# A change to a kernel

A Trainium2 kernel in raw Bass. Each change is traced through the code before it is run; then its result is given, and at the end why.

## The inputs

From the reference program:

~~~python
kernel_name = 'mk_xattn_ffn_d4_seqx_r8_5d6018'
~~~

The reference program's inputs, by name, type and shape:

~~~text
x: float32 [2, 512, 128]
ctx_768: float32 [2, 77, 96]
mask_BxS_bf1: bool [2, 512]
mask_BxS2_bf1: bool [2, 77]
mask_BxS2_bk0: bool [2, 77]
L0_xattn_Wq: float32 [128, 128]
L0_xattn_Wk: float32 [96, 128]
L0_xattn_Wv: float32 [96, 128]
L0_xattn_W_film_in: float32 [128, 256]
L0_xattn_b_film_in: float32 [256]
L0_xattn_W_film_out: float32 [128, 256]
L0_xattn_b_film_out: float32 [256]
L0_xattn_g_norm_in: float32 [128]
L0_xattn_b_norm_in: float32 [128]
L0_xattn_g_norm_out: float32 [128]
L0_xattn_b_norm_out: float32 [128]
L0_xattn_g_ffn: float32 [128]
L0_xattn_b_ffn: float32 [128]
L0_xattn_W1: float32 [128, 512]
L0_xattn_b1: float32 [512]
L0_xattn_W2: float32 [512, 128]
L0_xattn_b2: float32 [128]
L0_xattn_log_dt: float32 [128]
L0_xattn_A_re: float32 [128, 64]
L0_xattn_A_im: float32 [128, 64]
L0_xattn_C_re: float32 [128, 64]
L0_xattn_C_im: float32 [128, 64]
L0_xattn_D_skip: float32 [128]
L0_xattn_mod_gate: float32 []
L0_ffn_Wq: float32 [128, 1024]
L0_ffn_bq: float32 [1024]
L0_ffn_Wk: float32 [128, 1024]
L0_ffn_bk: float32 [1024]
L0_ffn_Wv: float32 [128, 1024]
L0_ffn_bv: float32 [1024]
L0_ffn_Wr: float32 [128, 16]
L0_ffn_br: float32 [16]
L0_ffn_Wo: float32 [256, 128]
L0_ffn_bo: float32 [128]
L1_xattn_Wq: float32 [128, 128]
L1_xattn_Wk: float32 [128, 96]
L1_xattn_Wv: float32 [128, 96]
L1_xattn_Wo: float32 [128, 128]
L1_ffn_signatures_raw: float32 [64, 128]
L1_ffn_knot_values: float32 [8]
L1_ffn_temperature: float32 [1]
L1_ffn_compress_w1: float32 [128, 32]
L1_ffn_compress_b1: float32 [32]
L1_ffn_compress_w2: float32 [32, 2]
L1_ffn_compress_b2: float32 [2]
L1_ffn_spline_w1: float32 [64, 2, 16]
L1_ffn_spline_b1: float32 [64, 16]
L1_ffn_spline_w2: float32 [64, 16, 1]
L1_ffn_spline_b2: float32 [64, 1]
L1_ffn_directions: float32 [64, 128]
L1_ffn_norm_gamma: float32 [128]
L1_ffn_norm_beta: float32 [128]
L1_ffn_output_scale: float32 [1]
L2_xattn_ln_x_g: float32 [96]
L2_xattn_ln_x_b: float32 [96]
L2_xattn_ln_l_g: float32 [128]
L2_xattn_ln_l_b: float32 [128]
L2_xattn_qn_g: float32 [64]
L2_xattn_kn_g: float32 [64]
L2_xattn_Wq: float32 [128, 128]
L2_xattn_Wkv: float32 [256, 96]
L2_xattn_Wlkv: float32 [256, 128]
L2_xattn_Wo: float32 [128, 128]
L2_xattn_bo: float32 [128]
L2_ffn_router_w: float32 [8, 128]
L2_ffn_expert_bias: float32 [8]
L2_ffn_w1: float32 [8, 256, 128]
L2_ffn_w3: float32 [8, 256, 128]
L2_ffn_w2: float32 [8, 128, 256]
L2_ffn_sw1: float32 [2, 256, 128]
L2_ffn_sw3: float32 [2, 256, 128]
L2_ffn_sw2: float32 [2, 128, 256]
L3_xattn_Wq: float32 [128, 1024]
L3_xattn_Wk: float32 [96, 1024]
L3_xattn_Wv: float32 [96, 1024]
L3_xattn_Wo: float32 [1024, 128]
L3_xattn_bo: float32 [128]
L3_ffn_W_fc: float32 [512, 128]
L3_ffn_ln_w: float32 [512]
L3_ffn_ln_b: float32 [512]
L3_ffn_W_proj: float32 [128, 512]
~~~

## The kernel

This version passes the check below. Parts that the changes do not touch are left out, as marked.

~~~python
import numpy as np
import concourse.bass as bass
from concourse import mybir
from contextlib import ExitStack
F32 = mybir.dt.float32
U32 = mybir.dt.uint32
I32 = mybir.dt.int32
U8 = mybir.dt.uint8
ALU = mybir.AluOpType
ACT = mybir.ActivationFunctionType
AX = mybir.AxisListType
P = 128
NB, S, D = 2, 512, 128
NT = NB * S // P
TB = S // P
NC, DC = 77, 96
TOK = NB * S
# ... lines 18 to 21 left out
NTL, TPC, NCL, GRID, CMP, KN = 64, 8, 8, 16, 32, 8
TABW = 2 * GRID + GRID + GRID + 1 + D
H2, D2 = 2, 64
# ... lines 25 to 56 left out
FOLD3 = ((0, 1), (1, 3), (3, 7), (7, 8))
def program(nc, A, out):
    ctx = ExitStack()
    with ctx:
        def sb(name, *shape, dt=F32):
            return ctx.enter_context(nc.sbuf_tensor(name, list(shape), dt))
        def sem(name):
            return ctx.enter_context(nc.semaphore(name))
        bank = [ctx.enter_context(nc.psum_tensor(f"bank{i}", [P, 512], F32)) for i in range(8)]
# ... lines 66 to 73 left out
        packed, loaded, V = {}, {}, {}
# ... lines 75 to 78 left out
        for k in PACKS:
# ... lines 80 to 87 left out
            at = 0
# ... lines 89 to 91 left out
        X = sb("X", P, NT, D)
        xn = sb("xn", P, NT, D)
        xnT = sb("xnT", P, TOK)
        tmp = sb("tmp", P, NT, D)
        tmp2 = sb("tmp2", P, NT, D)
        stats = sb("stats", P, NT, 6)
        mv = sb("mv", P, NT, 2)
        rstd = sb("rstd", P, NT)
        rtmp = sb("rtmp", P, NT)
        masks8 = sb("masks8", P, 2, NB, NC, dt=U8)
        tmask8 = sb("tmask8", P, NT, dt=U8)
        maskb = sb("maskb", P, 2, NB, NC)
        tmask = sb("tmask", P, NT)
        ident = V["ident"]
        x_loaded, masks_loaded = sem("x_loaded"), sem("masks_loaded")
        loaded["cols"] = (x_loaded, 16 * (1 + P // LA))
        dve_step, act_step, pool_step = sem("dve_step"), sem("act_step"), sem("pool_step")
        ln_moments, ln_rstd, ln_done = sem("ln_moments"), sem("ln_rstd"), sem("ln_done")
        ln_turned, ln_T = sem("ln_turned"), sem("ln_T")
        avg1_mm = sem("avg1_mm")
        row_added = sem("row_added")
# ... lines 113 to 117 left out
        l1f_act = sem("l1f_act")
# ... lines 119 to 129 left out
            def link(self, ins):
                self.n += 1
                ins.then_inc(self.s, 1)
                self.eng.wait_ge(self.s, self.n)
        def bc(col, *shape):
            while len(col.shape) < len(shape):
                col = col.unsqueeze(len(col.shape))
            return col.broadcast_to(list(shape))
        def bm(row, n):
            return row.unsqueeze(1).broadcast_to([row.shape[0], n, row.shape[1]])
        def halves():
            return [slice(b * TB, (b + 1) * TB) for b in range(NB)]
        def vec_aggregate(b):
            for t in range(b * TB, (b + 1) * TB):
                ins = nc.vector.bn_aggr(mv[:, t, :], stats[:, t, :])
            ins.then_inc(ln_moments, 1)
        def vec_moments(st, src, which=range(NB)):
            for b in which:
                for t in range(b * TB, (b + 1) * TB):
                    ins = nc.vector.bn_stats(stats[:, t, :], src[:, t, :])
                st.link(ins)
                vec_aggregate(b)
        def vec_tile_moments(st, src, t):
            st.link(nc.vector.bn_stats(stats[:, t, :], src[:, t, :]))
            ins = nc.vector.bn_aggr(mv[:, t, :], stats[:, t, :])
            if t % TB == TB - 1:
                ins.then_inc(ln_moments, 1)
        def pool_rstd(pool, st, i):
            for b, r in enumerate(halves()):
# ... lines 159 to 164 stand in the diff
                for t in range(b * TB, (b + 1) * TB):
                    nc.vector.tensor_scalar(dst[:, t, :], src[:, t, :], mv[:, t, 0:1], rstd[:, t:t + 1],
# ... lines 167 to 179 stand in the diff
        ROW_ADDED = (1, 3)
        x_final, heads_act = sem("x_final"), sem("heads_act")
        def pool_add_row(pool, row, after):
            pool.wait_ge(ln_done, after)
            nc.gpsimd.tensor_tensor(X[:], X[:], bm(row, NT), ALU.add).then_inc(row_added, 1)
        def pe_turn(pe, done, before, src, which=range(NB), banks=(0, 1)):
            for t in range(which[0] * TB, (which[-1] + 1) * TB):
                pe.wait_ge(done, before + t + 1)
                ins = nc.tensor.transpose(bank[banks[t // TB]][:, (t % TB) * P:(t % TB + 1) * P], src[:, t, :], ident)
                if t % TB == TB - 1:
                    ins.then_inc(ln_turned, 1)
        def pe_spin(into, n, width=P):
            for _ in range(n):
                nc.tensor.matmul(bank[into][:, 0:width], ident, packed["ctx"][:, 0:width], start=True, stop=True)
        def act_turned(act, n, scale=None, bias=None, which=range(NB), banks=(0, 1)):
            for b in which:
                act.wait_ge(ln_turned, NB * n + b + 1)
                dst = xnT[:, b * S:(b + 1) * S]
                if scale is None:
                    ins = nc.scalar.copy(dst, bank[banks[b]][:])
                elif bias is None:
                    ins = nc.scalar.activation(dst, bank[banks[b]][:], ACT.Copy, scale=scale)
                else:
                    ins = nc.scalar.activation(dst, bank[banks[b]][:], ACT.Identity, scale=scale, bias=bias)
                ins.then_inc(ln_T, 1)
# ... lines 205 to 226 left out
        xt = sb("xt", P, NT, D)
# ... lines 228 to 251 left out
        def sync_loads(sp):
            sp.dma_start(packed["cols"][:], A["cols"]).then_inc(loaded["cols"][0], 16)
            for g, r in enumerate(quarters()):
                sp.dma_start(X[r].rearrange("p (b q) d -> p b q d", b=NB), tokens(A["x"], g)).then_inc(x_loaded, 16)
            sp.dma_start(packed["ctx"][:], A["ctx"]).then_inc(loaded["ctx"][0], 16)
            sp.dma_start(packed["s4"][:], A["s4"]).then_inc(loaded["s4"][0], 16)
            sp.dma_start(masks8[:], A["masks"].partition_broadcast(P)).then_inc(masks_loaded, 16)
            sp.dma_start(tmask8[:], A["tmask"]).then_inc(masks_loaded, 16)
            sp.dma_start(packed["rows"][:], A["rows"].rearrange("a n -> (a n)").partition_broadcast(P)).then_inc(loaded["rows"][0], 16)
# ... lines 261 to 264 left out
            for k in ("l3f", "l1", "ffn0", "small0", "l2"):
                sp.dma_start(packed[k][:], A[k]).then_inc(loaded[k][0], 16)
            sp.wait_ge(s4_vec, V_GS)
            sp.dma_start(packed["dft"][:], A["dft"]).then_inc(loaded["dft"][0], 16)
            sp.wait_ge(y_mm, 2 * NB)
            sp.dma_start(packed["head0"], A["head0"]).then_inc(loaded["head0"][0], 16)
            sp.wait_ge(ff_out, NB)
            for k in ("moe", "l3"):
                sp.dma_start(packed[k], A[k]).then_inc(loaded[k][0], 16)
# ... lines 274 to 286 left out
        def act_ctx0(act):
            act.wait_ge(ctx0_mm, 1)
            nc.scalar.copy(kT0[:], bank[2][:, 0:NB * NC]).then_inc(ctx0_copy, 1)
            act.wait_ge(ctx0_mm, 2)
            nc.scalar.copy(vT0[:], bank[3][:, 0:NB * NC]).then_inc(ctx0_copy, 1)
            for h in range(H0):
                act.wait_ge(ctx0_mm, 3 + h)
                nc.scalar.copy(f0[:, :, h, :], bank[4 + h][:, 0:NB * NC].rearrange("p (b k) -> p b k", b=NB)).then_inc(ctx0_copy, 1)
        def act_vfilm(act):
            act.wait_ge(consts_set, 1)
            for b in range(NB):
                act.wait_ge(ctx0_mm, 3 + H0 + b)
                nc.scalar.copy(vfilm[0:NC, b, :], bank[6 + b][0:NC, :]).then_inc(ctx0_copy, 1)
        def pe_scores0(pe):
            for t in range(NT):
                if t == 0:
                    pe.wait_ge(ctx0_copy, 2 + H0)
                if t % TB == 0:
                    pe.wait_ge(ln_T, t // TB + 1)
# ... lines 306 to 313 left out
        def act_scores0(act, tiles):
            for t in tiles:
                act.wait_ge(s0_mm, t + 1)
                nc.scalar.copy(s0[:, t], bank[2 + t % 4][:, 0:H0 * NC].rearrange("p (h k) -> p h k", h=H0)).then_inc(s0_copy, 1)
# ... lines 318 to 377 left out
        def act_film(act, g):
            for t in GROUPS[g]:
                act.wait_ge(film_mm, 2 * (t + 1))
                src, dst = bank[6 + t % 2], film[t // TB][:, t % TB]
# ... lines 382 to 459 left out
        def pool_s4_gains(pool, st):
            L = st.link
# ... lines 462 to 489 left out
        def pool_s4(pool, st):
            G, L = nc.gpsimd, st.link
# ... lines 492 to 587 left out
        def pe_dft_x(pe, b, chunks):
            pe.wait_ge(*loaded["dft"])
            for q4 in chunks:
                pe.wait_ge(xk_ready, b * TB + q4 + 1)
                for j in range(4):
                    for c, m in enumerate(("cos", "sin")):
                        at = (j % 2) * 2 * D + c * D
# ... lines 595 to 599 left out
        def pe_dft_k(pe):
            pe.wait_ge(*loaded["dft"])
            pe.wait_ge(kern_act, 4)
            for j in range(4):
                for c, m in enumerate(("cos", "sin")):
                    at = (j % 2) * 2 * D + c * D
# ... lines 606 to 627 left out
        def act_dft(act):
            act.wait_ge(dft_mm, 1)
            for j in range(4):
                ins = nc.scalar.activation(kf[:, j].rearrange("p c d -> p (c d)"), bank[2 + j // 2][:, (j % 2) * 2 * D:(j % 2 + 1) * 2 * D], ACT.Copy,
                                           scale=V["wf"][:, j:j + 1])
# ... lines 633 to 972 left out
        def pool_bias(pool, i, row, ready):
            pool.wait_ge(ln_done, NT * (i + 1))
            nc.gpsimd.tensor_tensor(tmp[:], X[:], bm(row, NT), ALU.add).then_inc(ready, 1)
# ... lines 976 to 1057 left out
            nc.gpsimd.tensor_tensor(r1[:], vr1[:], V["half"][:, 0:NB], ALU.pow).then_inc(r1_ready, 1)
        def vec_l1x(dve, st):
# ... lines 1060 to 1076 left out
            Vv.tensor_tensor(mx1[:].rearrange("p (b q) -> p b q", b=NB), mx1[:].rearrange("p (b q) -> p b q", b=NB),
                             bc(r1[:], P, NB, TB), ALU.mult).then_inc(l1x_vec, 1)
# ... lines 1079 to 1098 left out
        got = part(arenaB, 5632, NT, TABW)
# ... lines 1100 to 1103 left out
        comp = sb("comp", P, NT, 2)
        hh1, hx1 = part(arenaB, 9032, NT, GRID), part(arenaB, 9160, NT, GRID)
        mag = sb("mag", P, NT)
# ... lines 1107 to 1121 left out
        def pe_l1f(pe):
            pe.wait_ge(sig_ready, 1)
            for b in range(NB):
                pe.wait_ge(ln_T, NB * 4 + b + 1)
# ... lines 1126 to 1129 left out
            for b in range(NB):
                nc.tensor.matmul(bank[4 + b][0:CMP, :], V["cw1"], xnT[:, b * S:(b + 1) * S], start=True, stop=True).then_inc(l1f_pe, 1)
            pe.wait_ge(l1f_act, 1 + NB)
# ... lines 1133 to 1146 left out
            for b in range(NB):
                pe.wait_ge(l1f_act, 6 + b)
# ... lines 1149 to 1154 left out
            pe.wait_ge(l1f_act, NT // 2 + 7)
            pe_fold3(pe, *FOLD3[2])
        def act_l1f(act):
            act.wait_ge(l1f_vec, 1)
            nc.scalar.activation(sg, sc1[:, :, 0:NCL], ACT.Exp, scale=-1.0).then_inc(l1f_act, 1)
            for b in range(NB):
                act.wait_ge(l1f_pe, b + 3)
                nc.scalar.activation(hT1[:, b * S:(b + 1) * S], bank[4 + b][0:CMP, :], ACT.Gelu, bias=V["cb1"][0:CMP]).then_inc(l1f_act, 1)
            act.wait_ge(l1f_vec, 2)
            nc.scalar.activation(comp[:], comp[:], ACT.Tanh).then_inc(l1f_act, 1)
            act.wait_ge(l1f_vec, 3)
            nc.scalar.activation(sg, cand, ACT.Exp, scale=-1.0).then_inc(l1f_act, 1)
            act_fold3(act, *FOLD3[0])
            act_fold3(act, *FOLD3[1])
            for b in range(NB):
                act.wait_ge(l1f_pe, 6 + b)
                nc.scalar.copy(ohT[:, b * S:(b + 1) * S], bank[b][0:NTL, :]).then_inc(l1f_act, 1)
            for b in range(NB):
                for m in range(b * TB // 2, (b + 1) * TB // 2):
                    act.wait_ge(l1f_pe, 8 + m)
                    nc.scalar.copy(got[:, 2 * m:2 * m + 2, :], bank[2 + m][:, 0:2 * TABW].rearrange("p (k n) -> p k n", k=2)).then_inc(l1f_act, 1)
# ... lines 1176 to 1201 left out
        def vec_l1f(dve, st):
# ... lines 1203 to 1208 left out
            dve.wait_ge(l1f_act, 1)
            vec_gates(st)
            dve.wait_ge(l1f_pe, 5)
            Vv.tensor_tensor(comp[:], bank[6][:, 0:2 * NT].rearrange("p (t c) -> p t c", c=2), bm(V["cb2"], NT), ALU.add).then_inc(l1f_vec, 1)
            first_best(st, ga, b81, ocl)
            for t in range(NT):
                ins = Vv.tensor_tensor(oh1[:, t].rearrange("p (c j) -> p c j", c=NCL), sc1[:, t, NCL:NG].rearrange("p (c j) -> p c j", c=NCL),
                                       bc(ocl[:, t], P, NCL, TPC), ALU.mult)
            st.link(ins)
            Vv.tensor_reduce(cand, oh1[:].rearrange("p t (c j) -> p t j c", c=NCL), AX.X, ALU.add).then_inc(l1f_vec, 1)
            dve.wait_ge(l1f_act, 5)
            vec_gates(st)
            first_best(st, ga, b81, osl)
            for r in halves():
# ... lines 1223 to 1256 stand in the diff
        KL = S
        cn2 = sb("cn2", NC, NB, DC)
        stc, mvc, rdc = sb("stc", NC, NB, 6), sb("mvc", NC, NB, 2), sb("rdc", NC, NB)
        cnT2 = sb("cnT2", DC, NB * NC)
        kvc = sb("kvc", NC, NB, 2 * D)
        sqc, ssc = part(diag[:].rearrange("p i h c -> p (i h c)"), 0, NB, D)[0:NC], sb("ssc", NC, NB, H2)
        kcT = sb("kcT", P, NB, NC)
        qkv2 = part(arenaB, 0, NT, 3 * D)
        sq2 = part(arenaB, 3072, NT, 2 * D)
        qT2, kT2 = part(arenaB, 5120, TOK), part(arenaB, 6144, TOK)
        pb2 = part(arenaB, 7168, 2, H2, KL)
        pc2 = sb("pc2", P, 2, H2, NC)
        sc2 = [part(v[:].rearrange("p t d -> p (t d)"), 0, TB * H2, NC) for v in (xt, xn)]
        pT2 = part(arenaB, 3072, 2, H2, KL)
        pcT2 = part(tmp2[:].rearrange("p t d -> p (t d)"), 0, 2, H2 * P)
        rb2, oT2 = part(tmp2[:].rearrange("p t d -> p (t d)"), 512, 2, P), part(tmp2[:].rearrange("p t d -> p (t d)"), 768, 2, P)
# ... lines 1273 to 1279 stand in the diff
            sem(f"{n}") for n in ("a2_mm", "a2_max", "a2_shift", "a2_exp", "a2_cexp", "a2_turned", "p2_dve", "p2_act", "pc2_act", "pv2_mm", "oT2_ready", "wo2_mm", "x2_added"))
        def vec_c2_moments(dve, st):
            dve.wait_ge(*loaded["l2"])
# ... lines 1283 to 1289 left out
        def pool_c2_rstd(pool, st):
            pool.wait_ge(c2_stats, 1)
            st.link(nc.gpsimd.tensor_scalar(rdc[:], mvc[:, :, 1], 1e-5, None, ALU.add))
            nc.gpsimd.tensor_tensor(rdc[:], rdc[:], V["half"][0:NC, 0:NB], ALU.pow).then_inc(c2_powers, 1)
        def vec_c2_norm(dve, st):
# ... lines 1295 to 1300 left out
            nc.vector.tensor_tensor(cn2[:], cn2[:], bm(V["lnx_b"][0:NC], NB), ALU.add).then_inc(c2_scaled, 1)
        def pe_c2(pe):
# ... lines 1303 to 1305 left out
            ins.then_inc(c2_mm, 1)
            pe.wait_ge(c2_copy, 1)
            for b in range(NB):
                ins = nc.tensor.matmul(bank[5][0:NC, b * 2 * D:(b + 1) * 2 * D], cnT2[:, b * NC:(b + 1) * NC], V["wkvT"][0:DC], start=True, stop=True)
            ins.then_inc(c2_mm, 1)
        def act_c2(act):
            act.wait_ge(c2_mm, 1)
            nc.scalar.copy(cnT2[:], bank[4][0:DC, 0:NB * NC]).then_inc(c2_copy, 1)
            act.wait_ge(c2_mm, 2)
            nc.scalar.copy(kvc[:], bank[5][0:NC, :].rearrange("p (b n) -> p b n", b=NB)).then_inc(c2_copy, 1)
        def vec_c2_squares(dve, st):
            dve.wait_ge(c2_copy, 2)
            st.link(nc.vector.tensor_tensor(sqc[:], kvc[:, :, 0:D], kvc[:, :, 0:D], ALU.mult))
            nc.vector.tensor_reduce(ssc[:].rearrange("p b h -> p (b h)"), sqc[:].rearrange("p b (h c) -> p (b h) c", h=H2), AX.X, ALU.add).then_inc(c2_stats, 1)
        def pool_c2_inv(pool, st):
            pool.wait_ge(c2_stats, 2)
            st.link(nc.gpsimd.tensor_scalar(ssc[:], ssc[:], 1.0 / D2, 1e-16, ALU.mult, ALU.max))
            nc.gpsimd.tensor_tensor(ssc[:].rearrange("p b h -> p (b h)"), ssc[:].rearrange("p b h -> p (b h)"),
                                    V["half"][0:NC, 0:NB * H2], ALU.pow).then_inc(c2_powers, 1)
        def vec_c2_scale(dve):
            dve.wait_ge(c2_powers, 2)
            for b in range(NB):
                kk = kvc[:, b, 0:D].rearrange("p (h c) -> p h c", h=H2)
                ins = nc.vector.tensor_tensor(kk, kk, bc(ssc[:, b], NC, H2, D2), ALU.mult)
            ins.then_inc(c2_scaled, 1)
        def pe_c2_keys(pe):
            pe.wait_ge(c2_scaled, 2)
            for b in range(NB):
                ins = nc.tensor.transpose(bank[5][:, b * NC:(b + 1) * NC], kvc[:, b, 0:D], ident[0:NC, 0:NC])
            ins.then_inc(c2_mm, 1)
# ... lines 1336 to 1410 stand in the diff
                    if n:
                        pe.wait_ge(a2_exp, H2 * (n - 1) + 1)
                    for h in range(H2):
                        r = slice(D2 * h, D2 * (h + 1))
# ... lines 1415 to 1426 stand in the diff
                        ins = nc.tensor.matmul(other[D2 * h:D2 * (h + 1), AT_R], ri2[:, t, h:h + 1].broadcast_to([P, D2]), ident, start=True, stop=True)
                    ins.then_inc(rb_mm, 1)
                    pe.wait_ge(p2_dve, t + 1)
# ... lines 1430 to 1432 left out
                    for k in range(TB + 1):
                        for h in range(H2):
                            if k < TB:
                                v, p = qkv2[:, t // TB * TB + k, 2 * D + h * D2:2 * D + (h + 1) * D2], pT2[:, t % 2, h, k * P:(k + 1) * P]
# ... lines 1437 to 1446 left out
                if 0 <= t < NT:
# ... lines 1448 to 1450 left out
                    for h in range(H2):
                        pe.wait_ge(a2_exp, H2 * t + h + 1)
                        for k in range(TB):
                            ins = nc.tensor.transpose(bank[3 + h][:, k * P:(k + 1) * P], pb2[:, t % 2, h, k * P:(k + 1) * P], ident)
                        ins.then_inc(a2_turned, 1)
                    pe.wait_ge(a2_cexp, t + 1)
# ... lines 1457 to 1473 stand in the diff
                        dve.wait_ge(a2_mm, H2 * n + h + 1)
# ... lines 1475 to 1480 stand in the diff
                    st.link(Vv.tensor_reduce(rsb[:, t], pc2[:, t % 2], AX.X, ALU.add))
                    st.link(Vv.tensor_tensor(rsa[:, t], rsa[:, t], rsb[:, t], ALU.add))
                    Vv.reciprocal(ri2[:, t], rsa[:, t]).then_inc(rinv_ready, 1)
# ... lines 1484 to 1491 left out
                if 0 <= t < NT:
                    if t == 0:
                        dve.wait_ge(row_added, 4)
# ... lines 1495 to 1510 left out
        def act_attend2(act):
            for n in range(NT + 2):
                t = n - 2
                if 0 <= t < NT:
# ... lines 1515 to 1517 left out
                    nc.scalar.copy(rb2[:, t % 2, :], bank[6 + (t + 1) % 2][:, AT_R]).then_inc(rb_copy, 1)
                if n < NT:
# ... lines 1520 to 1522 left out
                    for h in range(H2):
# ... lines 1524 to 1528 left out
                if 0 <= t < NT:
                    act.wait_ge(a2_turned, 3 * t + 2)
                    if t >= 2:
                        act.wait_ge(pv2_mm, t - 1)
# ... lines 1533 to 1544 stand in the diff
        e2x, wa, wb = sb("e2x", P, NT), sb("wa", P, NT), sb("wb", P, NT)
        cw, cwb = sb("cw", P, NT, NE), sb("cwb", P, NT, NE)
        hid2 = part(arenaB, 6528, 2, 2, S)
        xt_flat = xt[:].rearrange("p t d -> p (t d)")
# ... lines 1549 to 1556 left out
        def pe_moe(pe):
            for n in range(4 * NX + 2):
                if n == 0:
                    pe.wait_ge(ln_T, NB * 6 + 1)
                    pe.wait_ge(*loaded["moe"])
                if n == 2:
                    pe_turn(pe, ln_done, NT * 8, xn, [1], TURN8)
                    pe.wait_ge(ln_T, NB * 6 + 2)
# ... lines 1565 to 1568 left out
                if n < 4 * NX:
# ... lines 1570 to 1573 left out
                    nc.tensor.matmul(bank[n % 2][:], w[:, c * P:(c + 1) * P], xnT[:, b * S:(b + 1) * S], start=True, stop=True).then_inc(up_mm, 1)
# ... lines 1575 to 1602 left out
        def pool_moe(pool):
            pool.wait_ge(lg_diff, 1)
            nc.gpsimd.tensor_tensor(e2x[:], V["euler"].broadcast_to([P, NT]), e2x[:], ALU.pow).then_inc(lg_exp, 1)
# ... lines 1606 to 1680 left out
        kv3_mm, kv3_copy, f3_mm, f3_copy, vw3_out, vw3_in = sem("kv3_mm"), sem("kv3_copy"), sem("f3_mm"), sem("f3_copy"), [sem("vw3_out_even"), sem("vw3_out_odd")], sem("vw3_in")
        s3_mm, s3_max, s3_exp, s3_norm, s3_turned, pT3_act, pT3_dve, y3_mm, x3_added = (
            sem(n) for n in ("s3_mm", "s3_max", "s3_exp", "s3_norm", "s3_turned", "pT3_act", "pT3_dve", "y3_mm", "x3_added"))
        def pe_fold3(pe, first, last):
            for n in range(first, last + 1):
# ... lines 1686 to 1692 left out
                if c >= first:
                    cc = slice(c * P, (c + 1) * P)
                    pe.wait_ge(kv3_copy, 2 * c + 2)
                    if c:
                        pe.wait_ge(f3_copy, 4 * c)
# ... lines 1698 to 1706 left out
        def act_fold3(act, first, last):
            for n in range(first, last + 1):
                if n < last:
                    act.wait_ge(kv3_mm, 2 * n + 1)
                    if n >= 2:
                        act.wait_ge(f3_mm, 4 * (n - 1))
                    nc.scalar.copy(k3[:, n % 2, :], bank[2][:, 0:NB * NC]).then_inc(kv3_copy, 1)
                    act.wait_ge(kv3_mm, 2 * n + 2)
                    nc.scalar.copy(v3[:, n % 2, :], bank[3][:, 0:NB * NC]).then_inc(kv3_copy, 1)
                c = n - 1
                if c >= first:
                    for i in range(2):
                        act.wait_ge(f3_mm, 4 * c + i + 1)
                        nc.scalar.activation(f3[:, :, 2 * c + i, :], bank[4 + i][:, 0:NB * NC].rearrange("p (b k) -> p b k", b=NB), ACT.Copy,
                                             scale=D3 ** -0.5).then_inc(f3_copy, 1)
                    for i in range(2):
                        act.wait_ge(f3_mm, 4 * c + 3 + i)
                        if c >= 2:
                            act.wait_ge(vw3_out[c % 2], 16 * 4 * (c // 2))
                        nc.scalar.copy(vws[0:NC, c % 2, i], bank[6 + i][0:NC, 0:NB * D].rearrange("p (b d) -> p b d", b=NB)).then_inc(f3_copy, 1)
# ... lines 1727 to 1905 left out
        def act_gamma3(act):
            act.wait_ge(wsum_mm, 1)
            nc.scalar.copy(wgam[:], bank[7][:, 0:2]).then_inc(w3_act, 1)
# ... lines 1909 to 1917 left out
        def pool_ternary3(pool, st):
            G = nc.gpsimd
# ... lines 1920 to 1928 left out
        def pe_l3f(pe):
            pe.wait_ge(tern_ready, 1)
            for n in range(NT + 4):
                if n < NT:
                    if n == TB:
                        pe_turn(pe, ln_done, NT * 10, xn, [1])
                    pe.wait_ge(ln_T, NB * 8 + n // TB + 1)
                    if n >= 2:
                        pe.wait_ge(g3_ready, n - 1)
                    nc.tensor.matmul(bank[2 + n % 2][:], xnT[:, n * P:(n + 1) * P], V["wfcT"], start=True, stop=True).then_inc(h3_mm, 1)
# ... lines 1939 to 1957 left out
        def act_l3f(act):
            for n in range(NT + 3):
# ... lines 1960 to 1967 left out
                if 0 <= t < NT:
# ... lines 1969 to 1971 left out
                    for c in range(2):
                        ins = nc.scalar.activation(g3T[:, t % 3, c * P:(c + 1) * P], bank[4 + 2 * (t % 2)][:, c * P:(c + 1) * P], ACT.Identity,
                                                   scale=V["ln3w"][:, c:c + 1], bias=V["ln3b"][:, c:c + 1])
                    ins.then_inc(g3T_act, 1)
        def pool_l3f(pool, st):
            for t in range(NT):
                pool.wait_ge(mv3_ready, t + 1)
                st.link(nc.gpsimd.tensor_scalar(rd3[:, t:t + 1], mv3[:, t, 1:2], 1e-5, None, ALU.add))
                nc.gpsimd.tensor_tensor(rd3[:, t:t + 1], rd3[:, t:t + 1], V["half"][:, 0:1], ALU.pow).then_inc(rd3_ready, 1)
# ... lines 1981 to 2020 left out
        def _(pe):
# ... lines 2022 to 2053 left out
            pe_spin(6, 5, S)
            pe_turn(pe, ln_done, NT * 3, xn)
            pe_route(pe)
            pe_qk0(pe, 0)
            pe_v0(pe, 0)
            pe_qk0(pe, 1)
            pe_attend0(pe)
            pe_l1x(pe)
# ... lines 2062 to 2069 stand in the diff
            pe_attend3(pe)
            pe_l3f(pe)
        @block.scalar
        def _(act):
            st = Steps(act, act_step)
            act_ctx0(act)
            act_turned(act, 0)
# ... lines 2077 to 2121 left out
            act_turned(act, 2)
            act_route(act)
            act_qk0(act)
            act_attend0(act)
# ... lines 2126 to 2132 stand in the diff
            act_attend3(act)
            act_l3f(act)
        @block.gpsimd
        def _(pool):
            st = Steps(pool, pool_step)
# ... lines 2138 to 2144 stand in the diff
            pool_s4_rows(pool, st, range(4))
            pool_x2(pool, st, 0)
            pool_x2(pool, st, 1)
            pool_add_row(pool, V["b_out"], NT)
            pool_skip(pool, st, 0)
            pool_skip(pool, st, 1)
            pool_rstd(pool, st, 1)
            pool_c2_rstd(pool, st)
            pool_rstd(pool, st, 2)
            pool_rstd(pool, st, 3)
            pool_c2_inv(pool, st)
            pool.wait_ge(heads_ready, NB)
            pool_bias(pool, 3, V["bo0"], row_added)
            pool_ternary3(pool, st)
            pool_rstd(pool, st, 4)
# ... lines 2160 to 2170 stand in the diff
            pool_rstd(pool, st, 9)
            pool_bias(pool, 9, V["bo3"], row_added)
            pool_rstd(pool, st, 10)
            pool_l3f(pool, st)
        @block.vector
        def _(dve):
            st = Steps(dve, dve_step)
            dve.wait_ge(*loaded["cols"])
            vec_moments(st, X, [0])
            vec_dt(dve)
            vec_moments(st, X, [1])
# ... lines 2182 to 2210 left out
            vec_normalise(dve, 1, xt, tmp2, [0])
            vec_xt(dve, st, 1, range(2))
            vec_normalise(dve, 1, xt, tmp2, [1])
            vec_ffn0(dve, st)
            vec_normalise(dve, 3, X, xn)
            vec_route(dve, st)
            vec_v0(dve, 0)
            vec_attend0(dve, st)
            vec_normalise(dve, 4, X, xn, [1])
# ... lines 2220 to 2231 stand in the diff
            vec_attend3(dve, st)
            dve.wait_ge(x3_added, NT)
            vec_tile_moments(st, X, NT - 1)
            vec_l3f(dve, st)
# ... lines 2236 to 2321 left out
~~~

## The check

Each version is built for the chip and then run in the instruction-level simulator with its race detector on. The run must end, and the outputs must be finite and agree with the reference within bounds. A version can fail by a data race, a semaphore race, a deadlock, NaN or inf, wrong values, a read of memory that it has not written, or a refusal by the build. The simulator fills memory that was never written with NaN and refuses most reads of bytes that still belong to an earlier tile.

## Change 1, to the kernel above

~~~diff
--- before.py
+++ after.py
@@ -159,6 +159,11 @@
                 pool.wait_ge(ln_moments, NB * i + b + 1)
                 st.link(nc.gpsimd.tensor_scalar(rtmp[:, r], mv[:, r, 1], 1e-5, None, ALU.add))
                 nc.gpsimd.tensor_tensor(rstd[:, r], rtmp[:, r], V["half"][:, r], ALU.pow).then_inc(ln_rstd, 1)
+        def pool_rstd_of(pool, st, count, b):
+            r = halves()[b]
+            pool.wait_ge(ln_moments, count)
+            st.link(nc.gpsimd.tensor_scalar(rtmp[:, r], mv[:, r, 1], 1e-5, None, ALU.add))
+            nc.gpsimd.tensor_tensor(rstd[:, r], rtmp[:, r], V["half"][:, r], ALU.pow).then_inc(ln_rstd, 1)
         def vec_normalise(dve, i, src, dst, which=range(NB)):
             for b in which:
                 dve.wait_ge(ln_rstd, NB * i + b + 1)
@@ -167,13 +172,13 @@
                                             ALU.subtract, ALU.mult).then_inc(ln_done, 1)
         def vec_normalise_add(dve, i, src, g, which):
             for b in which:
-                dve.wait_ge(row_added, ROW_ADDED[i - 1])
-                dve.wait_ge(ln_rstd, NB * LN_ADDED[i - 1] + b + 1)
                 r = range(b * TB, (b + 1) * TB)
                 for t in r:
                     nc.vector.scalar_tensor_tensor(tmp[:, t, :], src[:, t, :], mv[:, t, 0:1], g, ALU.subtract, ALU.mult).then_inc(ln_done, 1)
+                dve.wait_ge(row_added, ROW_ADDED[i - 1])
+                dve.wait_ge(ln_rstd, NB * LN_ADDED[i - 1] + i * b + 1)
                 for t in r:
-                    dve.wait_ge(ln_done, NT * LN_ADDED[i - 1] + t + 1)
+                    dve.wait_ge(ln_done, NT * LN_ADDED[i - 1] + (i - 1) * b * TB + t + 1)
                     ins = nc.vector.scalar_tensor_tensor(X[:, t, :], tmp[:, t, :], rstd[:, t:t + 1], X[:, t, :], ALU.mult, ALU.add)
                 ins.then_inc(x_final, 1)
         LN_ADDED = (2, 6)
@@ -1223,34 +1228,38 @@
                 for t in range(r.start, r.stop):
                     ins = Vv.tensor_tensor(oh1[:, t].rearrange("p (c j) -> p c j", c=NCL), bm(osl[:, t], NCL), bc(ocl[:, t], P, NCL, TPC), ALU.mult)
                 ins.then_inc(l1f_vec, 1)
+        def vec_l1f_out(dve, st, b):
+            Vv, G_, r = nc.vector, GRID, halves()[b]
             dve.wait_ge(l1f_act, 4)
-            G_ = GRID
-            for b, r in enumerate(halves()):
-                dve.wait_ge(l1f_act, 9 + 2 * b)
-                h, x, g = hh1[:, r], hx1[:, r], got[:, r]
-                Vv.tensor_tensor(h, g[:, :, 0:G_], bc(comp[:, r, 0], P, TB, G_), ALU.mult)
-                st.link(Vv.tensor_tensor(x, g[:, :, G_:2 * G_], bc(comp[:, r, 1], P, TB, G_), ALU.mult))
-                st.link(Vv.tensor_tensor(h, h, x, ALU.add))
-                st.link(Vv.tensor_tensor(h, h, g[:, :, 2 * G_:3 * G_], ALU.add))
-                st.link(Vv.scalar_tensor_tensor(h, h, 0.0, g[:, :, 3 * G_:4 * G_], ALU.max, ALU.mult))
-                st.link(Vv.tensor_reduce(mag[:, r], h, AX.X, ALU.add))
-                st.link(Vv.tensor_tensor(mag[:, r], mag[:, r], g[:, :, 4 * G_], ALU.add))
-                st.link(Vv.tensor_scalar(mag[:, r], mag[:, r], V["oscale"], None, ALU.mult))
-                for t in range(r.start, r.stop):
-                    ins = Vv.scalar_tensor_tensor(xt[:, t, :], got[:, t, 4 * G_ + 1:TABW], mag[:, t:t + 1], xn[:, t, :], ALU.mult, ALU.add)
-                st.link(ins)
-                vec_moments(st, xt, [b])
+            dve.wait_ge(l1f_act, 9 + 2 * b)
+            h, x, g = hh1[:, r], hx1[:, r], got[:, r]
+            Vv.tensor_tensor(h, g[:, :, 0:G_], bc(comp[:, r, 0], P, TB, G_), ALU.mult)
+            st.link(Vv.tensor_tensor(x, g[:, :, G_:2 * G_], bc(comp[:, r, 1], P, TB, G_), ALU.mult))
+            st.link(Vv.tensor_tensor(h, h, x, ALU.add))
+            st.link(Vv.tensor_tensor(h, h, g[:, :, 2 * G_:3 * G_], ALU.add))
+            st.link(Vv.scalar_tensor_tensor(h, h, 0.0, g[:, :, 3 * G_:4 * G_], ALU.max, ALU.mult))
+            st.link(Vv.tensor_reduce(mag[:, r], h, AX.X, ALU.add))
+            st.link(Vv.tensor_tensor(mag[:, r], mag[:, r], g[:, :, 4 * G_], ALU.add))
+            st.link(Vv.tensor_scalar(mag[:, r], mag[:, r], V["oscale"], None, ALU.mult))
+            for t in range(r.start, r.stop):
+                ins = Vv.scalar_tensor_tensor(xt[:, t, :], got[:, t, 4 * G_ + 1:TABW], mag[:, t:t + 1], xn[:, t, :], ALU.mult, ALU.add)
+            st.link(ins)
+            vec_moments(st, xt, [b])
+        def vec_l1f_add(dve, st, b):
+            vec_normalise_add(dve, 2, xt, V["gam1"], [b])
+            dve.wait_ge(x_final, NB + b + 1)
+            vec_moments(st, X, [b])
         var2, mv2 = sb("var2", P, NT), sb("mv2", P, NT)
-        def pool_rstd_twice(pool, st, i, both):
-            pool.wait_ge(ln_rstd, NB * (i + 1))
+        def pool_rstd_twice(pool, st, count, r, both):
+            pool.wait_ge(ln_rstd, count)
             G = nc.gpsimd
-            st.link(G.tensor_tensor(var2[:], rstd[:], rstd[:], ALU.mult))
-            st.link(G.tensor_tensor(var2[:], var2[:], mv[:, :, 1], ALU.mult))
-            st.link(G.tensor_scalar(var2[:], var2[:], 1e-5, None, ALU.add))
-            ins = G.tensor_tensor(mv2[:], var2[:], V["half"][:, 0:NT], ALU.pow)
+            st.link(G.tensor_tensor(var2[:, r], rstd[:, r], rstd[:, r], ALU.mult))
+            st.link(G.tensor_tensor(var2[:, r], var2[:, r], mv[:, r, 1], ALU.mult))
+            st.link(G.tensor_scalar(var2[:, r], var2[:, r], 1e-5, None, ALU.add))
+            ins = G.tensor_tensor(mv2[:, r], var2[:, r], V["half"][:, r], ALU.pow)
             if both:
                 st.link(ins)
-                ins = G.tensor_tensor(mv2[:], mv2[:], rstd[:], ALU.mult)
+                ins = G.tensor_tensor(mv2[:, r], mv2[:, r], rstd[:, r], ALU.mult)
             ins.then_inc(twice_ready, 1)
         twice_ready = sem("twice_ready")
         stored = sem("stored")
@@ -1273,7 +1282,7 @@
         ss2, inv2 = sb("ss2", P, NT, 2 * H2), sb("inv2", P, NT, 2 * H2)
         nma, nmb, nm2 = sb("nma", P, NT, H2), sb("nmb", P, NB, H2, TB), sb("nm2", P, NT, H2)
         rsa, rsb, ri2 = sb("rsa", P, NT, H2), sb("rsb", P, NT, H2), sb("ri2", P, NT, H2)
-        c2_mm, c2_copy = sem("c2_mm"), sem("c2_copy")
+        c2_mm, c2_copy, c2_added = sem("c2_mm"), sem("c2_copy"), sem("c2_added")
         qkv2_mm, qkv2_copy, ss2_ready, inv2_ready, qk2_scaled, qk2_turned, qkT2_ready = (
             sem("qkv2_mm"), sem("qkv2_copy"), sem("ss2_ready"), sem("inv2_ready"), sem("qk2_scaled"), sem("qk2_turned"), sem("qkT2_ready"))
         a2_mm, a2_max, a2_shift, a2_exp, a2_cexp, a2_turned, p2_dve, p2_act, pc2_act, pv2_mm, oT2_ready, wo2_mm, x2_added = (
@@ -1336,75 +1345,79 @@
         def act_c2_keys(act):
             act.wait_ge(c2_mm, 3)
             nc.scalar.activation(kcT[:], bank[5][:, 0:NB * NC].rearrange("p (b k) -> p b k", b=NB), ACT.Copy, scale=V["kn"]).then_inc(c2_copy, 1)
-        def vec_latents(dve):
-            dve.wait_ge(twice_ready, 2)
-            for t in range(NT):
+        def vec_latents(dve, b):
+            dve.wait_ge(twice_ready, 2 + b)
+            for t in range(b * TB, (b + 1) * TB):
                 nc.vector.tensor_scalar(tmp2[:, t, :], X[:, t, :], mv[:, t, 0:1], mv2[:, t:t + 1], ALU.subtract, ALU.mult).then_inc(ln_done, 1)
         def pe_qkv2(pe):
             at = NB * DC
-            for t in range(NT):
-                if t % TB == 0:
-                    pe.wait_ge(ln_T, NB * 5 + t // TB + 1)
-                if t >= 4:
-                    pe.wait_ge(qkv2_copy, t - 3)
-                nc.tensor.matmul(bank[2 + t % 4][:, 0:3 * D], xnT[:, t * P:(t + 1) * P], packed["l2"][:, at:at + 3 * D],
-                                 start=True, stop=True).then_inc(qkv2_mm, 1)
-            pe.wait_ge(qkv2_copy, NT)
             pe_fold3(pe, *FOLD3[3])
-            pe_spin(1, 4, S)
+            pe.wait_ge(f3_copy, 4 * FOLD3[3][1])
+            for b in range(NB):
+                pe_turn(pe, ln_done, NT * 6 + TB + b * TB, tmp2, [b])
+                pe.wait_ge(ln_T, NB * 5 + b + 1)
+                for t in range(b * TB, (b + 1) * TB):
+                    if t >= 4:
+                        pe.wait_ge(qkv2_copy, t - 3)
+                    nc.tensor.matmul(bank[2 + t % 4][:, 0:3 * D], xnT[:, t * P:(t + 1) * P], packed["l2"][:, at:at + 3 * D],
+                                     start=True, stop=True).then_inc(qkv2_mm, 1)
+                pe_spin(6, 4 - 2 * b, S)
+            pe_turn_qk2(pe, 0, (0, 1))
+        def pe_turn_qk2(pe, b, into):
+            pe.wait_ge(qk2_scaled, b + 1)
             for w in range(2):
-                for b in range(NB):
-                    pe.wait_ge(qk2_scaled, b + 1)
-                    for q4 in range(TB):
-                        ins = nc.tensor.transpose(bank[2 * w + b][:, q4 * P:(q4 + 1) * P], qkv2[:, b * TB + q4, w * D:(w + 1) * D], ident)
-                    ins.then_inc(qk2_turned, 1)
-        def act_qkv2(act):
-            for t in range(NT):
-                act.wait_ge(qkv2_mm, t + 1)
-                nc.scalar.copy(qkv2[:, t, :], bank[2 + t % 4][:, 0:3 * D]).then_inc(qkv2_copy, 1)
-            act_fold3(act, *FOLD3[3])
+                for q4 in range(TB):
+                    ins = nc.tensor.transpose(bank[into[w]][:, q4 * P:(q4 + 1) * P], qkv2[:, b * TB + q4, w * D:(w + 1) * D], ident)
+                ins.then_inc(qk2_turned, 1)
+        def act_turned_qk2(act, b, out_of):
             act.wait_ge(inv2_ready, 1)
             for w, (dst, g) in enumerate(((qT2, qn2[:]), (kT2, V["kn"]))):
-                for b in range(NB):
-                    act.wait_ge(qk2_turned, 2 * w + b + 1)
-                    nc.scalar.activation(dst[:, b * S:(b + 1) * S], bank[2 * w + b][:], ACT.Copy, scale=g).then_inc(qkT2_ready, 1)
-        def vec_qkv2(dve, st):
-            for b in range(NB):
-                r = slice(b * TB, (b + 1) * TB)
-                dve.wait_ge(qkv2_copy, (b + 1) * TB)
-                st.link(nc.vector.tensor_tensor(sq2[:, r], qkv2[:, r, 0:2 * D], qkv2[:, r, 0:2 * D], ALU.mult))
-                nc.vector.tensor_reduce(ss2[:, r].rearrange("p t g -> p (t g)"), sq2[:, r].rearrange("p t (g c) -> p (t g) c", c=D2),
-                                        AX.X, ALU.add).then_inc(ss2_ready, 1)
-            for b in range(NB):
-                r = range(b * TB, (b + 1) * TB)
-                dve.wait_ge(inv2_ready, b + 2)
-                for t in r:
-                    v = qkv2[:, t, 0:2 * D].rearrange("p (g c) -> p g c", c=D2)
-                    ins = nc.vector.tensor_tensor(v, v, bc(inv2[:, t], P, 2 * H2, D2), ALU.mult)
-                ins.then_inc(qk2_scaled, 1)
+                act.wait_ge(qk2_turned, 2 * b + w + 1)
+                nc.scalar.activation(dst[:, b * S:(b + 1) * S], bank[out_of[w]][:], ACT.Copy, scale=g).then_inc(qkT2_ready, 1)
+        def act_qkv2(act):
+            act_fold3(act, *FOLD3[3])
+            for b in range(NB):
+                act_turned(act, 5, V["lnl_g"], V["lnl_b"], [b])
+                for t in range(b * TB, (b + 1) * TB):
+                    act.wait_ge(qkv2_mm, t + 1)
+                    nc.scalar.copy(qkv2[:, t, :], bank[2 + t % 4][:, 0:3 * D]).then_inc(qkv2_copy, 1)
+            act_turned_qk2(act, 0, (0, 1))
+        def vec_squares2(dve, st, b):
+            r = slice(b * TB, (b + 1) * TB)
+            dve.wait_ge(qkv2_copy, (b + 1) * TB)
+            st.link(nc.vector.tensor_tensor(sq2[:, r], qkv2[:, r, 0:2 * D], qkv2[:, r, 0:2 * D], ALU.mult))
+            nc.vector.tensor_reduce(ss2[:, r].rearrange("p t g -> p (t g)"), sq2[:, r].rearrange("p t (g c) -> p (t g) c", c=D2),
+                                    AX.X, ALU.add).then_inc(ss2_ready, 1)
+        def vec_scale2(dve, b):
+            dve.wait_ge(inv2_ready, b + 2)
+            for t in range(b * TB, (b + 1) * TB):
+                v = qkv2[:, t, 0:2 * D].rearrange("p (g c) -> p g c", c=D2)
+                ins = nc.vector.tensor_tensor(v, v, bc(inv2[:, t], P, 2 * H2, D2), ALU.mult)
+            ins.then_inc(qk2_scaled, 1)
         qn2 = sb("qn2", P, 1)
-        def pool_qkv2(pool, st):
+        def pool_qn2():
             nc.gpsimd.tensor_scalar(qn2[:], V["qn"], D2 ** -0.5, None, ALU.mult).then_inc(inv2_ready, 1)
-            for b in range(NB):
-                r = slice(b * TB, (b + 1) * TB)
-                pool.wait_ge(ss2_ready, b + 1)
-                st.link(nc.gpsimd.tensor_scalar(ss2[:, r], ss2[:, r], 1.0 / D2, 1e-16, ALU.mult, ALU.max))
-                nc.gpsimd.tensor_tensor(inv2[:, r].rearrange("p t g -> p (t g)"), ss2[:, r].rearrange("p t g -> p (t g)"),
-                                        V["half"][:, 0:TB * 2 * H2], ALU.pow).then_inc(inv2_ready, 1)
+        def pool_inv2(pool, st, b):
+            r = slice(b * TB, (b + 1) * TB)
+            pool.wait_ge(ss2_ready, b + 1)
+            st.link(nc.gpsimd.tensor_scalar(ss2[:, r], ss2[:, r], 1.0 / D2, 1e-16, ALU.mult, ALU.max))
+            nc.gpsimd.tensor_tensor(inv2[:, r].rearrange("p t g -> p (t g)"), ss2[:, r].rearrange("p t g -> p (t g)"),
+                                    V["half"][:, 0:TB * 2 * H2], ALU.pow).then_inc(inv2_ready, 1)
         score2 = lambda t, h: bank[(t * H2 + h) % 3]
         ctx2 = lambda t: sc2[t // TB].rearrange("p (h q) k -> p h q k", h=H2)[:, :, t % TB, :]
+        def pe_ctx2(b):
+            for q4 in range(TB):
+                for h in range(H2):
+                    r, t = slice(D2 * h, D2 * (h + 1)), b * TB + q4
+                    ins = nc.tensor.matmul(bank[6 + h][:, q4 * NC:(q4 + 1) * NC], qT2[r, t * P:(t + 1) * P], kcT[r, b, :],
+                                           start=True, stop=True)
+                    if q4 == TB - 1:
+                        ins.then_inc(c2_mm, 1)
         def pe_attend2(pe):
             pe.wait_ge(c2_copy, 3)
-            for b in range(NB):
-                pe.wait_ge(qkT2_ready, b + 1)
-                for q4 in range(TB):
-                    for h in range(H2):
-                        r, t = slice(D2 * h, D2 * (h + 1)), b * TB + q4
-                        ins = nc.tensor.matmul(bank[4 + b * H2 + h][:, q4 * NC:(q4 + 1) * NC], qT2[r, t * P:(t + 1) * P], kcT[r, b, :],
-                                               start=True, stop=True)
-                        if q4 == TB - 1:
-                            ins.then_inc(c2_mm, 1)
-            pe.wait_ge(qkT2_ready, 4)
+            pe.wait_ge(qkT2_ready, 1)
+            pe_ctx2(0)
+            pe.wait_ge(qkT2_ready, 2)
             for n in range(NT + 3):
                 if n < NT:
                     b = n // TB
@@ -1415,12 +1428,17 @@
                         nc.tensor.matmul(score2(n, h)[:], qT2[r, n * P:(n + 1) * P], kT2[r, b * S:(b + 1) * S], start=True, stop=True).then_inc(a2_mm, 1)
                 if n == NT + 1:
                     pe_turn(pe, ln_done, NT * 8, xn, [0])
+                if n == 2:
+                    pe.wait_ge(qkT2_ready, 4)
+                    pe_ctx2(1)
                 t = n - 2
                 if 0 <= t < NT:
                     own, other = bank[6 + t % 2], bank[6 + (t + 1) % 2]
                     pe.wait_ge(rinv_ready, NU + t + 1)
                     if t:
                         pe.wait_ge(oT2_ready, t)
+                    else:
+                        pe.wait_ge(c2_added, NB)
                     if t >= 2:
                         pe.wait_ge(x2_added, t - 1)
                     for h in range(H2):
@@ -1457,17 +1475,19 @@
                     for h in range(H2):
                         ins = nc.tensor.transpose(bank[5][0:NC, h * P:(h + 1) * P], pc2[:, t % 2, h, :], ident)
                     ins.then_inc(a2_turned, 1)
+                if n == 1:
+                    pe.wait_ge(c2_added, 1)
+                    pe_turn_qk2(pe, 1, (6, 7))
+        def vec_ctx2(dve, st, b):
+            for h in range(H2):
+                dve.wait_ge(c2_mm, 4 + b * H2 + h)
+                ins = nc.vector.tensor_tensor(sc2[b][:, h * TB:(h + 1) * TB, :], bank[6 + h][:, 0:TB * NC].rearrange("p (u k) -> p u k", k=NC),
+                                              bm(maskb[:, 1, b, :], TB), ALU.add)
+            ins.then_inc(c2_added, 1)
+            dve.wait_ge(c2_added, b + 1)
+            st.link(nc.vector.tensor_reduce(nmb[:, b].rearrange("p h q -> p (h q)"), sc2[b], AX.X, ALU.max, negate=True))
         def vec_attend2(dve, st):
             Vv = nc.vector
-            for i in range(NB * H2):
-                b, at = i // H2, i % H2 * TB
-                dve.wait_ge(c2_mm, 4 + i)
-                ins = Vv.tensor_tensor(sc2[b][:, at:at + TB, :], bank[4 + i][:, 0:TB * NC].rearrange("p (u k) -> p u k", k=NC),
-                                       bm(maskb[:, 1, b, :], TB), ALU.add)
-            st.link(ins)
-            for b in range(NB):
-                ins = Vv.tensor_reduce(nmb[:, b].rearrange("p h q -> p (h q)"), sc2[b], AX.X, ALU.max, negate=True)
-            st.link(ins)
             for n in range(NT + 4):
                 if n < NT:
                     for h in range(H2):
@@ -1475,6 +1495,10 @@
                         ins = Vv.tensor_reduce(nma[:, n, h:h + 1], score2(n, h)[:], AX.X, ALU.max, negate=True)
                     st.link(ins)
                     Vv.tensor_tensor(nm2[:, n, :], nma[:, n, :], nmb[:, n // TB, :, n % TB], ALU.min).then_inc(a2_max, 1)
+                if n == 1:
+                    vec_scale2(dve, 1)
+                if n == 2:
+                    vec_ctx2(dve, st, 1)
                 t = n - 1
                 if 0 <= t < NT:
                     dve.wait_ge(a2_cexp, t + 1)
@@ -1533,12 +1557,16 @@
                     nc.scalar.copy(pT2[:, t % 2, 1, :], bank[4][:]).then_inc(p2_act, 1)
                     act.wait_ge(a2_turned, 3 * t + 3)
                     nc.scalar.copy(pcT2[0:NC, t % 2, :], bank[5][0:NC, 0:H2 * P]).then_inc(pc2_act, 1)
+                if n == 1:
+                    act_turned_qk2(act, 1, (6, 7))
         def pool_attend2(pool):
             for n in range(NT):
                 pool.wait_ge(a2_max, n + 1)
                 if n >= 2:
                     pool.wait_ge(a2_turned, 3 * (n - 1))
                 nc.gpsimd.tensor_tensor(pc2[:, n % 2], ctx2(n), bc(nm2[:, n, :], P, H2, NC), ALU.add).then_inc(a2_shift, 1)
+                if n == 1:
+                    pool_bias(pool, 7, V["bo2"], row_added)
         NX = NE + NSH
         WE = 3 * HE
         lg, m8, ix8, ixf = sb("lg", P, NT, NE), sb("m8", P, NT, 8), sb("ix8", P, NT, 8, dt=U32), sb("ixf", P, NT, 8)
@@ -2062,8 +2090,6 @@
             pe_spin(2, 3, S)
             pe_turn(pe, ln_done, NT * 5, xn)
             pe_l1f(pe)
-            pe_spin(1, 5, S)
-            pe_turn(pe, ln_done, NT * 7, tmp2)
             pe_qkv2(pe)
             pe_attend2(pe)
             pe_moe(pe)
@@ -2126,7 +2152,6 @@
             act_l1x(act)
             act_turned(act, 4)
             act_l1f(act)
-            act_turned(act, 5, V["lnl_g"], V["lnl_b"])
             act_qkv2(act)
             act_attend2(act)
             act_moe(act)
@@ -2138,7 +2163,7 @@
             pool_dt(pool)
             pool_rstd(pool, st, 0)
             pool_masks(pool, st)
-            pool_rstd_twice(pool, st, 0, False)
+            pool_rstd_twice(pool, st, NB, slice(0, NT), False)
             pool_s4(pool, st)
             pool_s4_gains(pool, st)
             pool_gate(pool)
@@ -2160,11 +2185,13 @@
             pool_l1x(pool, st)
             pool_rstd(pool, st, 5)
             pool_add_row(pool, V["bet1"], NT * 6)
-            pool_rstd(pool, st, 6)
-            pool_rstd(pool, st, 7)
-            pool_rstd_twice(pool, st, 7, True)
-            pool_bias(pool, 7, V["bo2"], row_added)
-            pool_qkv2(pool, st)
+            pool_qn2()
+            for b in range(NB):
+                pool_rstd_of(pool, st, NB * 6 + 2 * b + 1, b)
+                pool_rstd_of(pool, st, NB * 6 + 2 * b + 2, b)
+                pool_rstd_twice(pool, st, NB * 6 + 2 * b + 2, halves()[b], True)
+            for b in range(NB):
+                pool_inv2(pool, st, b)
             pool_attend2(pool)
             pool_rstd(pool, st, 8)
             pool_moe(pool)
@@ -2220,12 +2247,16 @@
             vec_l1x(dve, st)
             vec_normalise(dve, 5, X, xn)
             vec_l1f(dve, st)
-            for b in range(NB):
-                vec_normalise_add(dve, 2, xt, V["gam1"], [b])
-                dve.wait_ge(x_final, NB + b + 1)
-                vec_moments(st, X, [b])
-            vec_latents(dve)
-            vec_qkv2(dve, st)
+            vec_l1f_out(dve, st, 0)
+            vec_l1f_add(dve, st, 0)
+            vec_l1f_out(dve, st, 1)
+            vec_latents(dve, 0)
+            vec_l1f_add(dve, st, 1)
+            vec_squares2(dve, st, 0)
+            vec_latents(dve, 1)
+            vec_scale2(dve, 0)
+            vec_squares2(dve, st, 1)
+            vec_ctx2(dve, st, 0)
             vec_attend2(dve, st)
             vec_normalise(dve, 8, X, xn, [1])
             vec_moe(dve, st)
~~~

### Trace

1. Hunks in order.
 - `pool_rstd_of` added: `rtmp`, `rstd`, `ln_moments`, `ln_rstd`.
 - `vec_normalise_add`: the waits on `row_added` and `ln_rstd` move below the first loop. Counts become `NB*LN_ADDED[i-1] + i*b + 1` and `NT*LN_ADDED[i-1] + (i-1)*b*TB + t + 1`.
 - `vec_l1f_out` is split off from `vec_l1f`, and `vec_l1f_add` takes the loop that stood in the vector block; `pool_rstd_twice` works on slices.
 - New semaphore `c2_added`.
 - `vec_latents`, `pe_qkv2`, `act_qkv2`, the vector squares and scale, and the pool pieces work per half. `pe_turn_qk2(1)` uses banks 6 and 7 inside attend2.
 - Context scores of both halves go through banks 6 and 7.
 - `pool_bias(7)` moves into `pool_attend2`; the queue lists are reordered.

2. Vector order and `ln_moments`. Six norms 0..5 give 12. Then out(0) makes 13, add(0) 14, out(1) 15, add(1) 16. The pool waits for NB*6+1=13, 14, then 15, 16. They match. The old order was out0, out1, add0, add1, also ending at 16, so `pool_rstd(8)` with NB*8+1 still fits.

3. `ln_rstd`: the pool increments to 13, 14, 15, 16. In `vec_normalise_add` with i=2, b=0 the wait is 12+0+1=13; with b=1 it is 12+2+1=15. Both match the rstd of the xt moments. For i=1, LN_ADDED=2, b=1: 4+1+1=6, the old value.

4. `ln_done` for i=2. Norm 5 leaves 48. add(0) adds 4 (52), latents(0) 4 (56), add(1) 4 (60), latents(1) 4 (64). The wait in add(0) for t=0..3 is 48+t+1=49..52. In add(1), t=4..7: 48+4+t+1=57..60. Both are exact. For i=1 the middle term is 0, as before.

5. Does anything in `vec_normalise_add` read `mv` early? The first loop now runs before the `ln_rstd` wait, and it reads `mv[:, t, 0:1]`, which the vector engine's own `bn_aggr` wrote. `vec_aggregate` only does `.then_inc(ln_moments, 1)` and no vector wait follows. In add(0), the code directly before is `vec_moments(st, xt, [b])`, whose last instructions are four `bn_aggr` on mv tiles 0..3, incrementing `ln_moments`. Then `scalar_tensor_tensor(tmp[:, 0, :], src[:, 0, :], mv[:, 0, 0:1], ...)` is issued with no wait between. Before the change, `dve.wait_ge(ln_rstd, ...)` covered this: the pool's rstd waited on `ln_moments`.

6. Is that read-after-write closed otherwise? The Trainium skill's Vector engine page says that the DRAIN does not make a same-engine read-after-write safe, and that a [P,1] statistic used as the next op's scalar is read stale. The passing code links every same-engine dependency: `st.link(ins)` stands between `bn_stats` and `bn_aggr` and after each chain step. That link waits for the last `bn_stats`, not for the `bn_aggr` that follow it. Tile 3's `bn_aggr` is three vector instructions before the read of tile 3's mean; tile 0's `bn_aggr` also has three instructions between it and the read of tile 0. The page names one intervening DVE op as removing the measured staleness, but only as a measurement; a detector that follows semaphores sees no edge.

7. Do bare same-engine pairs exist in the passing code? In `vec_l1f_out`, the first product `h` and the product `x` are followed by a link on the second only, and the third op reads both. So a wait on a later instruction's increment covers earlier ones in queue order, since the Vector queue is strict FIFO. That is completion by a later semaphore, though, and still a wait. `pool_rstd` has a link before the pow. `vec_normalise_add` itself waits on `ln_done` for each tile before its second loop reads `tmp`. Nothing printed has a same-engine read of a fresh write without any wait. The first use of mv after `bn_aggr` in `vec_normalise` waits on `ln_rstd`. The suspicion stays open.

8. Could a wait satisfied at issue lie between? For add(0) the sequence is vec_l1f_out(0) → its last statement `vec_moments` → `vec_l1f_add` → `vec_normalise_add`, whose first statement is now the loop. No wait. For add(1), `vec_latents(dve, 0)` comes between: it waits `twice_ready >= 2`, from rstd counts through 14, which reflects `ln_moments` 14, not the 15 that out(1)'s `bn_aggr` raise. So tiles 4..7 have four latents instructions in between but no ordering wait, at best a wait placed after the `bn_aggr` for an older event. The i=1 call may have the same shape, but the lines where its moments are taken are left out.

9. WAR on `mv`. add(0)'s `vec_moments(X,[0])` rewrites mv[0:4] after `x_final` of the second loop, which follows the first loop's reads. Pool `rstd_of` reading `mv` for count 13 finishes before `ln_rstd` 13, which the vector awaited. This closes. `stats` and `rstd` for half 0 follow the same chain: pool writes `rstd` for count 14 while the X update reading `rstd` has finished by `x_final`, ahead of `ln_moments` 14.

10. `tmp` readers. add(0) writes tmp[0:4] before the wait on `row_added`, whose value 3 comes from `pool_add_row(bet1)`; that operation reads X, not `tmp`. The earlier `tmp` user, a bias, was consumed before norm 5. X is written in the second loop, after `row_added`. Closed.

11. `twice_ready`: the first call gives 1, then 2 and 3; latents wait 2+b. `tmp2` half 0 is transposed by `pe_turn` at ln_done 48+4+t+1 = 53..56, half 1 at 56+5..8 = 61..64. Both match step 4. `ln_turned` and `ln_T` reach 11, 12 and `act_turned(5)` waits match.

12. Banks 6 and 7: c2 half 0 scores are read by the vector before `c2_added` 1; the PE then turns qk2(1) there at n=1. The copies raise `qkT2_ready` to 4 before `pe_ctx2(1)`, and `c2_added` 2 gates t=0's output. `pe_spin(6)` writes come after `f3_copy`. No cycle appears: vector scale2(1) precedes the PE's wait at n=1, and the vector's n=1 max needs only a2_mm. `pool_inv2(1)` precedes `pool_attend2`. `vec_ctx2(1)` at n=2 waits c2_mm 6, 7, after the scalar copy at n=1. Closed.

13. Weighing. Semaphore counts, banks and deadlock candidates hold. The read of `mv[:, t, 0:1]` directly behind the `bn_aggr` that writes it has lost the `ln_rstd` wait that ordered it, on every schedule. The forecast is that the race detector reports an unordered access on `mv` in `vec_normalise_add`, before any value is compared.

Verdict before the run: it fails with a data race (chance of passing: 15 in 100).

### Result

The version failed with a data race.

~~~text
RaceCondition: Single-core race (core 0)
READ(mv) without proper synchronization with prior op WRITE(mv) which is DVE instruction #414, but this READ is only synchronized with DVE instructions through #413.
Prior Instruction I-4851 : DVE BNStatsAggregate wait:S[dve_step]>=75 out=[dt.float32@mv_set:[[16, 128], [1, 2]]] in=[dt.float32@stats_set:[[48, 128], [1, 6]]] 
Current Instruction I-4855 : DVE TensorScalarPtr out=[dt.float32@tmp_set:[[1024, 128], [1, 128]]] in=[dt.float32@xt_set:[[1024, 128], [1, 128]], dt.float32@mv_set:[[16, 128], [1, 1]], dt.float32@in_rows_set+512:[[1685, 128], [1, 128]]] op0=AluOpType.subtract reverse0=False op1=AluOpType.mult reverse1=False apply_transpose=False is_tensor_scalar_addr=False is_scalar_tensor_tensor=True is_tensor_tensor_scan=False negate_second_output=False  update:S[ln_done]++1
~~~

## Trying a fix

Step 5 found it. DVE #414 (I-4851) is tile 0's `bn_aggr`; the link covers only #413; I-4855 is the `tmp` read of `mv`, with `xt` as source. A repair must order all four `bn_aggr`: a `ln_moments` wait at the same count, ahead of the loop, serving every call.

~~~diff
--- before.py
+++ after.py
@@ -173,4 +173,5 @@
         def vec_normalise_add(dve, i, src, g, which):
             for b in which:
+                dve.wait_ge(ln_moments, NB * LN_ADDED[i - 1] + i * b + 1)
                 r = range(b * TB, (b + 1) * TB)
                 for t in r:
~~~

The last `bn_aggr` of a half raises `ln_moments`, so counts 13 and 15 cover both `xt` halves before `tmp` is written, while the `ln_rstd` wait stays below. The vector queue has already issued those increments, so no cycle arises. For i=1 the counts equal those `pool_rstd` awaits. A hidden second fault in the reordered attention half, or in left-out users of `tmp`, remains the main risk. Chance of passing: 83 in 100.

The patched version passed the check.

The run confirms that one wait on the `bn_aggr` increments clears the reported race and that no second fault was hidden behind it under this check; the patched version was not run on a chip. It cures the fault rather than quieting the check: the wait puts an edge between each `bn_aggr` of the half and the read of its mean. The centering loop still stands ahead of the waits on `ln_rstd` and `row_added`, so no part of the change is given up. The i=1 call is left out of the print.

## Why change 1 failed

The rule that decides the case: on the Vector engine a read after a write needs a wait that covers the write, or an explicit drain, between the two, and the check credits no instructions in between; the Trainium skill's Vector engine page says that the DRAIN does not make such a read safe. Before the change the `ln_rstd` wait supplied that edge by way of the pool, which raises `ln_rstd` only after waiting on `ln_moments`.

Harm on a chip is unclear. The page measured stale [P,1] scalars for consecutive ops and saw one intervening DVE op remove them. In the i=2 call three instructions lie between each tile's `bn_aggr` and its read in half 0, and seven in half 1, where the four latents come between. Not run on a chip.

The trace in hindsight. Step 5 decided it, and steps 6 and 8 hold in what decides the case: the link stands before the `bn_aggr`, and no later wait covers them. Step 6's "links every same-engine dependency" is too wide: the passing code orders `bn_aggr` before the reads of `mv` in `vec_normalise` by the `ln_rstd` wait, as step 7 says, and not by a link. The result settles the doubt left open in steps 6 and 7, whether the checker objects with three instructions between. Step 8's remark on the i=1 call and step 10's "was consumed before norm 5" rested on left-out lines. The patched version, which differs from the failing one by one line, bears out the closures of the counts, banks and deadlock candidates under this check.

To carry over. When a wait is moved below a loop to start work earlier, list every operand that loop reads and find which wait ordered each one, including values the same Vector engine wrote and whose only ordering ran through another engine's semaphore.
